# A change to a kernel

A Trainium2 kernel in raw Bass. Each change is traced through the code before it is run; then its result is given, and at the end why.

## The inputs

The reference program's inputs, by name, type and shape:

~~~text
L0_attn_x: float32 [16, 256, 128]
L0_attn_W_el: float32 [128, 24]
L0_attn_b_el: float32 [24]
L0_attn_W_le: float32 [24, 128]
L0_attn_b_le: float32 [128]
L0_ffn_router_w: float32 [64, 128]
L0_ffn_e_bias: float32 [64]
L0_ffn_Wg: float32 [64, 128, 64]
L0_ffn_Wu: float32 [64, 128, 64]
L0_ffn_Wd: float32 [64, 64, 128]
L0_ffn_SWg: float32 [128, 128]
L0_ffn_SWu: float32 [128, 128]
L0_ffn_SWd: float32 [128, 128]
~~~

## The kernel

This version passes the check below. Parts that the changes do not touch are left out, as marked.

~~~python
from contextlib import ExitStack
import concourse.bass as bass
from concourse import mybir
ALU = mybir.AluOpType
ACT = mybir.ActivationFunctionType
AX = mybir.AxisListType
F32 = mybir.dt.float32
F32R = mybir.dt.float32r
BF16 = mybir.dt.bfloat16
I32 = mybir.dt.int32
P = 128
D = 128
CODE = 24
CHECK = 12
NE = 64
NG = 8
GE = NE // NG
TOPG = 4
DI = 64
PAIR = 2
NPAIR = NE // PAIR
SCALE = 2.5
LN_EPS = 1e-5
FD_EPS = 1e-10
SCALES = (2, 4, 8, 16, 32)
BIG = 3.0e38
SIG_HALF = 2.0 ** -24
C_IDENT = 0
C_DFT = 128
C_HB = 256
C_WB = 384
C_TRI = 512
C_IOTA = 576
C_KA = 640
C_KA2 = 641
C_EIDX = 642
C_ONE = 643
C_LX = 644
NCONST = 652
def recurrent_block_kernel(nc, x, const, w_el, wle_pad, bel_col, router_t, e_bias, wgu, wd, shared, out):
    T = x.shape[0]
    NT = T // P
    NCH = 4
    CT = NT // NCH
    QT = NT // 4
    BLK = 512
    TB = BLK // P
    NB = T // BLK
    HALF = T // 2
    HB = HALF // BLK
    ND = 2 * HB
    x_rows = x.rearrange("(p j) e -> p (j e)", j=NT)
    out_rows = out.rearrange("(p j) e -> p (j e)", j=NT)
    coef_dram = nc.dram_tensor("coef_by_expert", [NE, T], F32).ap()
    with ExitStack() as ctx:
        def sb(name, shape, dt=F32):
            return ctx.enter_context(nc.sbuf_tensor(name, shape, dt))
        def sem(name):
            return ctx.enter_context(nc.semaphore(name))
        gu_ps = ctx.enter_context(nc.psum_tensor("gu_ps", [P, 4, BLK], F32))
        y_ps = ctx.enter_context(nc.psum_tensor("y_ps", [P, 4, BLK], F32))
        x_sb = sb("x_sb", [P, NT * D])
        cst = sb("cst", [P, NCONST])
# ... lines 64 to 73 left out
        xh = sb("xh", [P, T], F32R)
        xl = sb("xl", [P, T], F32R)
# ... lines 76 to 83 left out
        dim = sb("dim", [1, 4])
# ... lines 85 to 100 left out
        s_sb = sb("s_sb", [P, NT * D])
# ... lines 102 to 121 left out
        used = sb("used", [P, NCH, NE])
# ... lines 123 to 127 left out
        act_c = sb("act_c", [NE, 1])
        rk = sb("rk", [NE, 6])
        place = sb("place", [NE, NE])
        order = sb("order", [1, NE + 2 * PAIR], I32)
        nact = sb("nact", [1, 1], I32)
        WP = 3 * D
# ... lines 134 to 139 left out
        cb = [sb(f"cb{b}", [P, HALF]) for b in range(2)]
        ones = sb("ones", [P, BLK])
        sg = [sb(f"sg{b}", [P, BLK]) for b in range(2)]
        mt = [sb(f"mt{b}", [P, BLK]) for b in range(2)]
        ht = [sb(f"ht{b}", [P, BLK]) for b in range(2)]
        hh = [sb(f"hh{b}", [P, BLK], F32R) for b in range(2)]
        hl = [sb(f"hl{b}", [P, BLK], F32R) for b in range(2)]
        res = xn[:, 0:HALF]
        gt = xn[:, HALF:T].rearrange("p (b n) -> p b n", n=BLK)
        ident = cst[:, C_IDENT:C_IDENT + P]
# ... lines 150 to 193 left out
        s_ready = sem("s_ready")
        coef_ready = sem("coef_ready")
        coeft_ps_ready = sem("coeft_ps_ready")
        coeft_ready = sem("coeft_ready")
        coeft_out = [sem(f"coeft_out{c}") for c in range(NCH)]
        used_ready = sem("used_ready")
        used_ps_ready = sem("used_ps_ready")
        active_ready = sem("active_ready")
        rank_ps_ready = sem("rank_ps_ready")
        place_ready = sem("place_ready")
        order_ps_ready = sem("order_ps_ready")
        order_ready = sem("order_ready")
        sw_h_ready = sem("sw_h_ready")
        sw_l_ready = sem("sw_l_ready")
        H = []
# ... lines 209 to 211 left out
                "m_ready", "h_ready", "hh_ready", "hl_ready", "down_done", "gt_ready", "gback_ready",
                "gs_ready", "res_ready", "res_out")})
        block = ctx.enter_context(nc.Block())
        def tile(buf, j):
            return buf[:, j * D:(j + 1) * D]
        def blocks_of(h, b):
            return slice(h * HALF + b * BLK, h * HALF + (b + 1) * BLK)
        def pairs(n_active):
            return (n_active + 1) // 2
        @block.sync
        def _(sp):
            sp.dma_start(cst[:, :], const).then_inc(cst_in, 16)
            w = CT * D
            for c in range(NCH):
                sp.dma_start(x_sb[:, c * w:(c + 1) * w], x_rows[:, c * w:(c + 1) * w]).then_inc(x_in[c], 16)
            for dst, src in ((rt_sb, router_t), (wel_sb, w_el), (wle_sb, wle_pad), (bel_sb, bel_col), (sraw, shared)):
                sp.dma_start(dst[:, :], src).then_inc(small_in, 16)
            sp.dma_start(eb_sb[:, :], e_bias.to_broadcast([P, NE])).then_inc(small_in, 16)
            by_tile = coef_dram.rearrange("e (c t a p) -> e c t a p", c=NCH, a=2, p=P)
            for c in range(NCH):
                sp.wait_ge(coeft_ready, c + 1)
                for a in range(2):
                    sp.dma_start(by_tile[:, c, :, a, :],
                                 coef_t[a * NE:(a + 1) * NE, c, :].rearrange("e (t p) -> e t p", p=P)
                                 ).then_inc(coeft_out[c], 16)
            for c in range(NCH):
                sp.wait_ge(coeft_out[c], 32)
            sp.wait_ge(order_ready, 3)
            n_pairs = pairs(sp.value_load(nact[0:1, 0:1], min_val=1, max_val=NE))
            def experts(k):
                return [sp.value_load(order[0:1, bass.ds(PAIR * (k - 1) + m, 1)], min_val=0, max_val=NE - 1)
                        for m in range(PAIR)]
            gate_up = raw[:, 0:2 * D].rearrange("p (what m i) -> p m what i", what=2, m=PAIR)
            def load_weights(h, chosen):
                s = H[h]
                for m, e in enumerate(chosen):
                    pick = bass.ds(e, 1)
                    sp.dma_start(gate_up[:, m], wgu[pick].rearrange("a h w i -> (a h) w i")).then_inc(s["raw_in"], 16)
                    sp.dma_start(raw[m * DI:(m + 1) * DI, 2 * D:3 * D],
                                 wd[pick].rearrange("a i h -> (a i) h")).then_inc(s["raw_in"], 16)
            def load_coefs(h, chosen, b):
                for m, e in enumerate(chosen):
                    sp.dma_start(cb[b][m * DI:(m + 1) * DI, :],
                                 coef_dram[bass.ds(e, 1), h * HALF:(h + 1) * HALF].to_broadcast([DI, HALF])
                                 ).then_inc(H[h][f"cb_in{b}"], 16)
            for h in range(2):
                s = H[h]
                chosen = experts(1)
                if h == 1:
                    o = H[0]
                    sp.wait_ge(o["w_l_ready"], n_pairs + 1)
                load_weights(h, chosen)
                if h == 1:
                    sp.wait_ge(o["h_ready"], (n_pairs + 1) * HB)
                    sp.wait_ge(o["cb_in0"], (n_pairs + 2) // 2 * 32)
                    sp.wait_ge(o["cb_in1"], (n_pairs + 1) // 2 * 32)
                load_coefs(h, chosen, 0)
                def load_next(k, b):
                    chosen = experts(k + 1)
                    sp.wait_ge(s["w_l_ready"], k)
                    load_weights(h, chosen)
                    sp.wait_ge(s["h_ready"], k * HB)
                    load_coefs(h, chosen, b)
                load_next(1, 1)
                with sp.Fori(0, NPAIR // 2) as i:
                    for b in range(2):
                        k = i * 2 + (b + 2)
                        with sp.If(k <= n_pairs):
                            load_next(k, b)
                for g in range(HB):
                    sp.wait_ge(s["res_ready"], g + 1)
                    at = slice((h * HALF // BLK + g) * BLK, (h * HALF // BLK + g + 1) * BLK)
                    sp.dma_start(out_rows[:, at], res[:, g * BLK:(g + 1) * BLK]).then_inc(s["res_out"], 16)
            for h in range(2):
                sp.wait_ge(H[h]["res_out"], 16 * HB)
        @block.tensor
        def _(pe):
            def mm3(out_ap, lhs, rhs, start=True):
                (lh, ll), (rh, rl) = lhs, rhs
                pe.matmul(out_ap, ll, rh, start=start, stop=False, skip_group_check=True)
                pe.matmul(out_ap, lh, rl, start=False, stop=False, skip_group_check=True)
                return pe.matmul(out_ap, lh, rh, start=False, stop=True, skip_group_check=True)
            pe.wait_ge(cst_in, 16)
            def transposes(g):
                pe.wait_ge(xn_ready, g // 2 + 1)
                if g >= 4:
                    pe.wait_ge(xl_ready, g - 3)
                for t in range(TB):
                    last = pe.transpose(gu_ps[:, g % 4, t * P:(t + 1) * P], tile(xn, g * TB + t), ident)
                last.then_inc(xt_ready, 1)
            def logits(g):
                pe.wait_ge(xl_ready, g + 1)
                if g == 0:
                    pe.wait_ge(rt_l_ready, 1)
                for t in range(TB):
                    j = g * TB + t
                    at = j % CT * NE
                    last = mm3(y_ps[:, j // CT, at:at + NE], (tile(xh, j), tile(xl, j)), (rt_h[:, :], rt_l[:, :]))
                last.then_inc(logit_ready, 1)
# ... lines 311 to 315 left out
            misc = gu_ps[:, 3, :]
            pe.wait_ge(xl_ready, NB)
            pe.wait_ge(dim_ready, 1)
            pe.matmul(misc[:, 0:1], cst[0:1, C_ONE:C_ONE + 1].to_broadcast([1, P]), dim[0:1, 3:4], start=True, stop=True).then_inc(dimb_ready, 1)
            pe.wait_ge(dftf_ready, 1)
            pe.matmul(misc[:, 128:256], dft_f[:, :], dft, start=True, stop=True).then_inc(circ_ps_ready, 1)
            pe.wait_ge(circ_ready, 1)
            pe.matmul(misc[:, 256:256 + CODE], circ[:, :], wel_sb[:, :], start=True, stop=True).then_inc(cel_ps_ready, 1)
            pe.wait_ge(cel_l_ready, 1)
            for c in range(2):
# ... lines 326 to 333 left out
            for c in range(2):
                pe.wait_ge(bits_ready, c + 1)
                pe.matmul(gu_ps[:, 2 + c, :], hb_bf[:, :], bits[:, c * BLK:(c + 1) * BLK],
                          start=True, stop=True).then_inc(syn_ps_ready, 1)
            for c in range(2):
                pe.wait_ge(syn_ready, c + 1)
                pe.matmul(gu_ps[:, c, :], wb_bf[:, :], syn[:, c * BLK:(c + 1) * BLK],
                          start=True, stop=True).then_inc(wt_ps_ready, 1)
            pe.wait_ge(circ_l_ready, 1)
            pe.wait_ge(wle_l_ready, 1)
            pe.wait_ge(corr_ready, 2)
            for g in range(NB):
                if g >= 4:
                    pe.wait_ge(s_ready, g - 3)
                for t in range(TB):
                    j = g * TB + t
# ... lines 350 to 361 left out
                    last = pe.transpose(y_ps[:, c, t * P:(t + 1) * P],
                                        coef[:, c % 2, 2 * t:2 * t + 2, :].rearrange("p t e -> p (t e)"), ident)
                last.then_inc(coeft_ps_ready, 1)
            pe.wait_ge(s_ready, NB)
            pe.wait_ge(used_ready, 1)
            for c in range(NCH):
                last = pe.matmul(misc[0:NE, 0:1], used[:, c, :], cst[:, C_ONE:C_ONE + 1], start=(c == 0),
                                 stop=(c == NCH - 1))
            last.then_inc(used_ps_ready, 1)
            pe.wait_ge(active_ready, 1)
            pe.matmul(misc[0:NE, 8:9], cst[0:NE, C_TRI:C_TRI + NE], act_c[:, :], start=True, stop=True)
            pe.matmul(misc[0:NE, 9:10], cst[0:NE, C_ONE:C_ONE + 1].to_broadcast([NE, NE]), act_c[:, :],
                      start=True, stop=True).then_inc(rank_ps_ready, 1)
            pe.wait_ge(place_ready, 1)
            pe.matmul(misc[0:1, 64:64 + NE], cst[0:NE, C_EIDX:C_EIDX + 1], place[:, :],
                      start=True, stop=True).then_inc(order_ps_ready, 1)
            pe.wait_ge(order_ready, 3)
            pe.wait_ge(coeft_ready, NCH)
            pe.wait_ge(sw_l_ready, 1)
            n_pairs = pairs(pe.value_load(nact[0:1, 0:1], min_val=1, max_val=NE))
            S = (sw_h, sw_l)
            W = [(w_h[b], w_l[b]) for b in range(2)]
            def down(h, n, b, w, first):
                s = H[h]
                pe.wait_ge(s["hl_ready"], n + 1)
                wh, wl = (v[:, 2 * D:3 * D] for v in w)
                mm3(y_ps[:, b, :], (wh, wl), (hh[b % 2][:, :], hl[b % 2][:, :]),
                    start=first).then_inc(s["down_done"], 1)
            def pair(h, k, w, before):
                s = H[h]
                for b in range(HB):
                    n = k * HB + b
                    if not isinstance(n, int) or n >= 2:
                        pe.wait_ge(s["m_ready"], n - 1)
                    at = blocks_of(h, b)
                    for what, name in ((0, "g_ready"), (1, "u_ready")):
                        wh, wl = (v[:, what * D:(what + 1) * D] for v in w)
                        mm3(gu_ps[:, 2 * (b % 2) + what, :], (wh, wl), (xh[:, at], xl[:, at])).then_inc(s[name], 1)
                    if b >= 2:
                        down(h, n - 2, b - 2, w, before is None)
                    elif before is not None:
                        down(h, n - 2, b + 2, before, before is S)
            for h in range(2):
                s = H[h]
                if h == 1:
                    pe.wait_ge(H[0]["gs_ready"], HB)
                pair(h, 0, S, None)
                pe.wait_ge(s["w_l_ready"], 1)
                pair(h, 1, W[0], S)
                with pe.Fori(0, NPAIR // 2) as i:
                    for b in range(2):
                        k = i * 2 + (b + 2)
                        with pe.If(k <= n_pairs):
                            pe.wait_ge(s["w_l_ready"], k)
                            pair(h, k, W[1 - b], W[b])
                last_n = n_pairs * HB
                with pe.If((n_pairs % 2) > 0):
                    down(h, last_n + 2, 2, W[0], False)
                    down(h, last_n + 3, 3, W[0], False)
                with pe.Else():
                    down(h, last_n + 2, 2, W[1], False)
                    down(h, last_n + 3, 3, W[1], False)
                for g in range(HB):
                    pe.wait_ge(s["gt_ready"], g + 1)
                    for t in range(TB):
                        last = pe.transpose(gu_ps[:, g, t * P:(t + 1) * P], gt[:, g, t * P:(t + 1) * P], ident)
                    last.then_inc(s["gback_ready"], 1)
        @block.scalar
        def _(act):
            def chain(ins, count):
                ins.then_inc(act_step, 1)
                act.wait_ge(act_step, count)
# ... lines 434 to 441 left out
            for g in range(NB):
                act.wait_ge(xt_ready, g + 1)
                act.activation(xh[:, g * BLK:(g + 1) * BLK], gu_ps[:, g % 4, :], ACT.Copy).then_inc(xh_ready, 1)
            for c in range(NCH):
                act.wait_ge(logit_ready, 2 * c + 2)
# ... lines 447 to 452 left out
            act.wait_ge(circ_ps_ready, 1)
            act.activation(circ[:, :], gu_ps[:, 3, 128:256], ACT.Copy).then_inc(circ_ready, 1)
            act.wait_ge(circ_ready, 1)
            act.activation(circ_h[:, :], circ[:, :], ACT.Copy).then_inc(circ_h_ready, 1)
# ... lines 457 to 461 left out
            for g in range(NB):
                act.wait_ge(s_ps_ready, g + 1)
                act.activation(s_sb[:, g * BLK:(g + 1) * BLK], gu_ps[:, g % 4, :], ACT.Copy).then_inc(s_ready, 1)
            for c in range(NCH):
                act.wait_ge(coeft_ps_ready, c + 1)
                act.activation(coef_t[:, c, :], y_ps[:, c, :], ACT.Copy).then_inc(coeft_ready, 1)
            act.wait_ge(order_ready, 3)
            n_pairs = pairs(act.value_load(nact[0:1, 0:1], min_val=1, max_val=NE))
            def split_high(h, k, b):
                s = H[h]
                act.wait_ge(s["raw_in"], 64 * k)
                act.activation(w_h[b][:, :], raw[:, :], ACT.Copy).then_inc(s["w_h_ready"], 1)
            def high(h, n, b):
                s = H[h]
                act.wait_ge(s["h_ready"], n + 1)
                if not isinstance(n, int) or n >= 2:
                    act.wait_ge(s["down_done"], n - 1)
                act.activation(hh[b % 2][:, :], ht[b % 2][:, :], ACT.Copy).then_inc(s["hh_ready"], 1)
            def pair(h, k, nxt):
                s = H[h]
                for b in range(HB):
                    n = k * HB + b
                    act.wait_ge(s["g_ready"], n + 1)
                    act.activation(sg[b % 2][:, :], gu_ps[:, 2 * (b % 2), :], ACT.Silu).then_inc(s["silu_ready"], 1)
                    if not isinstance(n, int) or n >= 1:
                        high(h, n - 1, (b - 1) % HB)
                    if b == 2:
                        if not isinstance(k, int) or k >= 2:
                            act.wait_ge(s["down_done"], k * HB)
                        split_high(h, k + 1, nxt)
            for h in range(2):
                s = H[h]
                pair(h, 0, 0)
                pair(h, 1, 1)
                with act.Fori(0, NPAIR // 2) as i:
                    for b in range(2):
                        k = i * 2 + (b + 2)
                        with act.If(k <= n_pairs):
                            pair(h, k, b)
                high(h, n_pairs * HB + (HB - 1), HB - 1)
                act.wait_ge(s["down_done"], (n_pairs + 1) * HB)
                for g in range(HB):
                    act.activation(gt[:, g, :], y_ps[:, g, :], ACT.Silu).then_inc(s["gt_ready"], 1)
        @block.vector
        def _(dve):
            steps = [0]
            def then(ins):
                steps[0] += 1
                ins.then_inc(dve_step, 1)
                dve.wait_ge(dve_step, steps[0])
# ... lines 512 to 548 left out
            then(dve.tensor_reduce(mm2[:, 1:2], mm[:, 1, :], AX.X, ALU.min))
            dve.tensor_scalar(mm2[:, 1:2], mm2[:, 1:2], -1.0, None, ALU.mult).then_inc(mm_ready, 1)
            for g in range(NB):
                dve.wait_ge(xh_ready, g + 1)
# ... lines 553 to 565 left out
            for i, sc in enumerate(SCALES):
                then(dve.tensor_scalar(over[0:1, 0:sc * sc], blk[0:1, 0:sc * sc], cnt[0:1, i:i + 1], None, ALU.is_gt))
                then(dve.tensor_reduce(sums[0:1, i:i + 1], over[0:1, 0:sc * sc], AX.X, ALU.add))
            dve.tensor_scalar(sums[0:1, 0:5], sums[0:1, 0:5], 1.0, None, ALU.max).then_inc(cnt_ready, 1)
            dve.wait_ge(ln_ready, 1)
            then(dve.tensor_tensor(sums[0:1, 0:5], cnt[0:1, 0:5], cst[0:1, C_LX:C_LX + 5], ALU.mult))
            then(dve.tensor_reduce(dim[0:1, 0:1], sums[0:1, 0:5], AX.X, ALU.add))
            dve.tensor_scalar(dim[0:1, 3:4], dim[0:1, 0:1], 1.0, 2.0, ALU.max, ALU.min).then_inc(dim_ready, 1)
            dve.wait_ge(dimb_ready, 1)
            then(dve.tensor_copy(dimc[:, :], gu_ps[:, 3, 0:1]))
# ... lines 576 to 591 left out
            dve.tensor_copy(hb_bf[:, :], cst[:, C_HB:C_HB + P]).then_inc(hbwb_ready, 1)
            dve.tensor_copy(wb_bf[:, :], cst[:, C_WB:C_WB + P]).then_inc(hbwb_ready, 1)
            dve.wait_ge(wle_h_ready, 1)
            dve.tensor_tensor(wle_l[:, :], wle_sb[:, :], wle_h[:, :].bitcast(F32), ALU.subtract).then_inc(wle_l_ready, 1)
            dve.wait_ge(sw_h_ready, 1)
            dve.tensor_tensor(sw_l[:, :], sraw[:, :], sw_h[:, :].bitcast(F32), ALU.subtract).then_inc(sw_l_ready, 1)
            dve.wait_ge(circ_h_ready, 1)
            dve.tensor_tensor(circ_l[:, :], circ[:, :], circ_h[:, :].bitcast(F32), ALU.subtract).then_inc(circ_l_ready, 1)
# ... lines 600 to 605 left out
            for c in range(2):
                dve.wait_ge(lat_ready, c + 1)
                dve.tensor_scalar(bits[:, c * BLK:(c + 1) * BLK], gu_ps[:, c, :], bel_sb[:, 0:1], SIG_HALF,
                                  ALU.add, ALU.is_gt).then_inc(bits_ready, 1)
            for c in range(2):
                dve.wait_ge(syn_ps_ready, c + 1)
                dve.tensor_scalar(syn[:, c * BLK:(c + 1) * BLK], gu_ps[:, 2 + c, :], 0.5, None, ALU.is_gt)\
                   .then_inc(syn_ready, 1)
            for c in range(2):
                at = slice(c * BLK, (c + 1) * BLK)
                dve.wait_ge(wt_ps_ready, c + 1)
                then(dve.scalar_tensor_tensor(pat[:, at], gu_ps[:, c, :], 3.5, syn[:, at], ALU.is_le, ALU.mult))
                dve.tensor_tensor(corr[:, at], bits[:, at], pat[:, at], ALU.not_equal).then_inc(corr_ready, 1)
            for c in range(NCH):
                sc = score[:, c * CT:(c + 1) * CT, :]
# ... lines 621 to 659 left out
                dve.tensor_tensor(coef[:, c % 2, :, :], wsel[:, :, :],
                                  winv[:, :].unsqueeze(2).to_broadcast([P, CT, NE]), ALU.mult).then_inc(coef_ready, 1)
            dve.tensor_scalar(used[:, :, :], anyc[:, :, :], -BIG, None, ALU.is_equal).then_inc(used_ready, 1)
            misc = gu_ps[:, 3, :]
            dve.wait_ge(used_ps_ready, 1)
            dve.tensor_scalar(act_c[:, :], misc[0:NE, 0:1], 0.5, None, ALU.is_gt).then_inc(active_ready, 1)
            dve.wait_ge(rank_ps_ready, 1)
            then(dve.tensor_copy(rk[:, 0:2], misc[0:NE, 8:10]))
            then(dve.tensor_tensor(rk[:, 2:3], rk[:, 1:2], rk[:, 0:1], ALU.subtract))
            then(dve.tensor_tensor(rk[:, 2:3], rk[:, 2:3], cst[0:NE, C_EIDX:C_EIDX + 1], ALU.add))
            then(dve.tensor_tensor(rk[:, 3:4], rk[:, 0:1], rk[:, 2:3], ALU.subtract))
            then(dve.tensor_tensor(rk[:, 3:4], rk[:, 3:4], act_c[:, :], ALU.mult))
            then(dve.tensor_tensor(rk[:, 4:5], rk[:, 3:4], rk[:, 2:3], ALU.add))
            dve.tensor_scalar(place[:, :], cst[0:NE, C_IOTA:C_IOTA + NE], rk[:, 4:5], None, ALU.is_equal)\
               .then_inc(place_ready, 1)
            dve.tensor_copy(nact[:, :], rk[0:1, 1:2]).then_inc(order_ready, 1)
            dve.wait_ge(order_ps_ready, 1)
            dve.tensor_copy(order[0:1, 0:NE], misc[0:1, 64:64 + NE]).then_inc(order_ready, 1)
            dve.wait_ge(order_ready, 2)
            dve.tensor_copy(dim[0:1, 1:2], dim[0:1, 0:1]).then_inc(order_ready, 1)
            dve.wait_ge(order_ready, 3)
            n_pairs = pairs(dve.value_load(nact[0:1, 0:1], min_val=1, max_val=NE))
            def split_low(h, k, b):
                s = H[h]
                dve.wait_ge(s["w_h_ready"], k)
                dve.tensor_tensor(w_l[b][:, :], raw[:, :], w_h[b][:, :].bitcast(F32), ALU.subtract)\
                   .then_inc(s["w_l_ready"], 1)
            def low(h, n, b):
                s = H[h]
                dve.wait_ge(s["hh_ready"], n + 1)
                dve.tensor_tensor(hl[b % 2][:, :], ht[b % 2][:, :], hh[b % 2][:, :].bitcast(F32), ALU.subtract)\
                   .then_inc(s["hl_ready"], 1)
            def pair(h, k, nxt):
                s = H[h]
                for b in range(HB):
                    n = k * HB + b
                    dve.wait_ge(s["silu_ready"], n + 1)
                    dve.wait_ge(s["u_ready"], n + 1)
                    if not isinstance(n, int) or n >= 2:
                        dve.wait_ge(s["h_ready"], n - 1)
                    dve.tensor_tensor(mt[b % 2][:, :], gu_ps[:, 2 * (b % 2) + 1, :], sg[b % 2][:, :], ALU.mult)\
                       .then_inc(s["m_ready"], 1)
                    if not isinstance(n, int) or n >= 1:
                        low(h, n - 1, (b - 1) % HB)
                    if b == 2:
                        split_low(h, k + 1, nxt)
            for h in range(2):
                s = H[h]
                pair(h, 0, 0)
                pair(h, 1, 1)
                with dve.Fori(0, NPAIR // 2) as i:
                    for b in range(2):
                        k = i * 2 + (b + 2)
                        with dve.If(k <= n_pairs):
                            pair(h, k, b)
                low(h, n_pairs * HB + (HB - 1), HB - 1)
                for g in range(HB):
                    at = slice(g * BLK, (g + 1) * BLK)
                    of = slice(h * HALF + g * BLK, h * HALF + (g + 1) * BLK)
                    dve.wait_ge(s["gback_ready"], g + 1)
                    if h == 1:
                        dve.wait_ge(H[0]["res_out"], 16 * HB)
                    dve.tensor_tensor(res[:, at], gu_ps[:, g, :], s_sb[:, of], ALU.mult).then_inc(s["gs_ready"], 1)
                    dve.wait_ge(s["gs_ready"], g + 1)
                    dve.tensor_tensor(res[:, at], res[:, at], x_sb[:, of], ALU.add).then_inc(s["res_ready"], 1)
        @block.gpsimd
        def _(pool):
            pool.memset(ones[:, :], 1.0).then_inc(pool_step, 1)
            pool.wait_ge(pool_step, 1)
            pool.wait_ge(mm_ready, 1)
            pool.partition_all_reduce(mmr[:, :], mm2[:, :], P, bass.bass_isa.ReduceOp.max).then_inc(mmr_ready, 1)
            pool.wait_ge(order_ready, 3)
            n_pairs = pairs(pool.value_load(nact[0:1, 0:1], min_val=1, max_val=NE))
            def pair(h, k, b_cb):
                s = H[h]
                for b in range(HB):
                    n = k * HB + b
                    pool.wait_ge(s["m_ready"], n + 1)
                    if not isinstance(n, int) or n >= 2:
                        pool.wait_ge(s["hl_ready"], n - 1)
                    if b_cb is None:
                        pool.tensor_tensor(ht[b % 2][:, :], mt[b % 2][:, :], ones[:, :], ALU.mult)\
                            .then_inc(s["h_ready"], 1)
                    else:
                        pool.tensor_tensor(ht[b % 2][:, :], mt[b % 2][:, :], cb[b_cb][:, b * BLK:(b + 1) * BLK],
                                           ALU.mult).then_inc(s["h_ready"], 1)
            for h in range(2):
                s = H[h]
                if h == 1:
                    pool.wait_ge(H[0]["hl_ready"], (n_pairs + 1) * HB)
                pair(h, 0, None)
                pool.wait_ge(s["cb_in0"], 32)
                pair(h, 1, 0)
                with pool.Fori(0, NPAIR // 2) as i:
                    for b in range(2):
                        k = i * 2 + (b + 2)
                        with pool.If(k <= n_pairs):
                            pool.wait_ge(s[f"cb_in{1 - b}"], i * 32 + 32 * (b + 1))
                            pair(h, k, 1 - b)
def _constants():
# ... lines 760 to 788 left out
def kernel(L0_attn_x, L0_attn_W_el, L0_attn_b_el, L0_attn_W_le, L0_attn_b_le, L0_ffn_router_w, L0_ffn_e_bias,
# ... lines 790 to 814 left out
    args = {n: nc.dram_tensor(f"in_{n}", a.shape, mybir.dt.from_np(a.dtype), kind="ExternalInput").ap()
            for n, a in arrays.items()}
    out = nc.dram_tensor("out_y", arrays["x"].shape, F32, kind="ExternalOutput").ap()
# ... lines 818 to 821 left out
~~~

## The check

Each version is built for the chip and then run in the instruction-level simulator with its race detector on. The run must end, and the outputs must be finite and agree with the reference within bounds. A version can fail by a data race, a semaphore race, a deadlock, NaN or inf, wrong values, a read of memory that it has not written, or a refusal by the build. The simulator fills memory that was never written with NaN and refuses most reads of bytes that still belong to an earlier tile. The race detector takes semaphore waits and drains, with what follows from them, as order. Queue order serves between TensorE's matmuls and transposes, except in the row-tile case below; on another engine it does not order a compute instruction's write after an earlier compute instruction's read, whatever the distance. It also counts as data races, when nothing orders them, two engines on one PSUM bank and 32-partition quadrant, reads included; two matmuls from different row tiles of one tiling mode into one bank and quadrant; and two Pool instructions in which different Q7 cores both read or both write the same 16 partitions, the cores being counted from each operand's start partition. A wait on an engine's compute instruction covers its earlier compute instructions. Most reads of SBUF or PSUM bytes last written under another tensor's name are refused, padding included.

## Change 1, to the kernel above

~~~diff
--- before.py
+++ after.py
@@ -212,6 +212,7 @@
                 "m_ready", "h_ready", "hh_ready", "hl_ready", "down_done", "gt_ready", "gback_ready",
                 "gs_ready", "res_ready", "res_out")})
         block = ctx.enter_context(nc.Block())
+        listing = y_ps[:, 3, :]
         def tile(buf, j):
             return buf[:, j * D:(j + 1) * D]
         def blocks_of(h, b):
@@ -236,7 +237,7 @@
                                  ).then_inc(coeft_out[c], 16)
             for c in range(NCH):
                 sp.wait_ge(coeft_out[c], 32)
-            sp.wait_ge(order_ready, 3)
+            sp.wait_ge(order_ready, 2)
             n_pairs = pairs(sp.value_load(nact[0:1, 0:1], min_val=1, max_val=NE))
             def experts(k):
                 return [sp.value_load(order[0:1, bass.ds(PAIR * (k - 1) + m, 1)], min_val=0, max_val=NE - 1)
@@ -254,6 +255,11 @@
                     sp.dma_start(cb[b][m * DI:(m + 1) * DI, :],
                                  coef_dram[bass.ds(e, 1), h * HALF:(h + 1) * HALF].to_broadcast([DI, HALF])
                                  ).then_inc(H[h][f"cb_in{b}"], 16)
+            def store_results(h):
+                for g in range(HB):
+                    sp.wait_ge(H[h]["res_ready"], g + 1)
+                    at = slice(h * HALF + g * BLK, h * HALF + (g + 1) * BLK)
+                    sp.dma_start(out_rows[:, at], res[:, g * BLK:(g + 1) * BLK]).then_inc(H[h]["res_out"], 16)
             for h in range(2):
                 s = H[h]
                 chosen = experts(1)
@@ -266,6 +272,8 @@
                     sp.wait_ge(o["cb_in0"], (n_pairs + 2) // 2 * 32)
                     sp.wait_ge(o["cb_in1"], (n_pairs + 1) // 2 * 32)
                 load_coefs(h, chosen, 0)
+                if h == 1:
+                    store_results(0)
                 def load_next(k, b):
                     chosen = experts(k + 1)
                     sp.wait_ge(s["w_l_ready"], k)
@@ -278,10 +286,7 @@
                         k = i * 2 + (b + 2)
                         with sp.If(k <= n_pairs):
                             load_next(k, b)
-                for g in range(HB):
-                    sp.wait_ge(s["res_ready"], g + 1)
-                    at = slice((h * HALF // BLK + g) * BLK, (h * HALF // BLK + g + 1) * BLK)
-                    sp.dma_start(out_rows[:, at], res[:, g * BLK:(g + 1) * BLK]).then_inc(s["res_out"], 16)
+            store_results(1)
             for h in range(2):
                 sp.wait_ge(H[h]["res_out"], 16 * HB)
         @block.tensor
@@ -362,50 +367,61 @@
                     last = pe.transpose(y_ps[:, c, t * P:(t + 1) * P],
                                         coef[:, c % 2, 2 * t:2 * t + 2, :].rearrange("p t e -> p (t e)"), ident)
                 last.then_inc(coeft_ps_ready, 1)
-            pe.wait_ge(s_ready, NB)
-            pe.wait_ge(used_ready, 1)
-            for c in range(NCH):
-                last = pe.matmul(misc[0:NE, 0:1], used[:, c, :], cst[:, C_ONE:C_ONE + 1], start=(c == 0),
-                                 stop=(c == NCH - 1))
-            last.then_inc(used_ps_ready, 1)
-            pe.wait_ge(active_ready, 1)
-            pe.matmul(misc[0:NE, 8:9], cst[0:NE, C_TRI:C_TRI + NE], act_c[:, :], start=True, stop=True)
-            pe.matmul(misc[0:NE, 9:10], cst[0:NE, C_ONE:C_ONE + 1].to_broadcast([NE, NE]), act_c[:, :],
-                      start=True, stop=True).then_inc(rank_ps_ready, 1)
-            pe.wait_ge(place_ready, 1)
-            pe.matmul(misc[0:1, 64:64 + NE], cst[0:NE, C_EIDX:C_EIDX + 1], place[:, :],
-                      start=True, stop=True).then_inc(order_ps_ready, 1)
-            pe.wait_ge(order_ready, 3)
-            pe.wait_ge(coeft_ready, NCH)
-            pe.wait_ge(sw_l_ready, 1)
-            n_pairs = pairs(pe.value_load(nact[0:1, 0:1], min_val=1, max_val=NE))
             S = (sw_h, sw_l)
             W = [(w_h[b], w_l[b]) for b in range(2)]
+            def count_uses():
+                pe.wait_ge(coeft_ready, NCH)
+                pe.wait_ge(used_ready, 1)
+                for c in range(NCH):
+                    last = pe.matmul(listing[0:NE, 0:1], used[:, c, :], cst[:, C_ONE:C_ONE + 1], start=(c == 0),
+                                     stop=(c == NCH - 1))
+                last.then_inc(used_ps_ready, 1)
+            def rank():
+                pe.wait_ge(active_ready, 1)
+                pe.matmul(listing[0:NE, 8:9], cst[0:NE, C_TRI:C_TRI + NE], act_c[:, :], start=True, stop=True)
+                pe.matmul(listing[0:NE, 9:10], cst[0:NE, C_ONE:C_ONE + 1].to_broadcast([NE, NE]), act_c[:, :],
+                          start=True, stop=True).then_inc(rank_ps_ready, 1)
+            def list_experts():
+                pe.wait_ge(place_ready, 1)
+                pe.matmul(listing[0:1, 64:64 + NE], cst[0:NE, C_EIDX:C_EIDX + 1], place[:, :],
+                          start=True, stop=True).then_inc(order_ps_ready, 1)
             def down(h, n, b, w, first):
                 s = H[h]
                 pe.wait_ge(s["hl_ready"], n + 1)
+                if first and h == 1:
+                    pe.wait_ge(H[0]["gs_ready"], b + 1)
                 wh, wl = (v[:, 2 * D:3 * D] for v in w)
                 mm3(y_ps[:, b, :], (wh, wl), (hh[b % 2][:, :], hl[b % 2][:, :]),
                     start=first).then_inc(s["down_done"], 1)
+            def gate_up(h, n, b, w):
+                s = H[h]
+                if not isinstance(n, int) or n >= 2:
+                    pe.wait_ge(s["m_ready"], n - 1)
+                at = blocks_of(h, b)
+                for what, name in ((0, "g_ready"), (1, "u_ready")):
+                    wh, wl = (v[:, what * D:(what + 1) * D] for v in w)
+                    mm3(gu_ps[:, 2 * (b % 2) + what, :], (wh, wl), (xh[:, at], xl[:, at])).then_inc(s[name], 1)
             def pair(h, k, w, before):
-                s = H[h]
                 for b in range(HB):
                     n = k * HB + b
-                    if not isinstance(n, int) or n >= 2:
-                        pe.wait_ge(s["m_ready"], n - 1)
-                    at = blocks_of(h, b)
-                    for what, name in ((0, "g_ready"), (1, "u_ready")):
-                        wh, wl = (v[:, what * D:(what + 1) * D] for v in w)
-                        mm3(gu_ps[:, 2 * (b % 2) + what, :], (wh, wl), (xh[:, at], xl[:, at])).then_inc(s[name], 1)
+                    gate_up(h, n, b, w)
                     if b >= 2:
-                        down(h, n - 2, b - 2, w, before is None)
-                    elif before is not None:
+                        down(h, n - 2, b - 2, w, False)
+                    else:
                         down(h, n - 2, b + 2, before, before is S)
-            for h in range(2):
-                s = H[h]
-                if h == 1:
-                    pe.wait_ge(H[0]["gs_ready"], HB)
-                pair(h, 0, S, None)
+            def down_last(h, b):
+                n = n_pairs * HB + b
+                with pe.If((n_pairs % 2) > 0):
+                    down(h, n, b, W[0], False)
+                with pe.Else():
+                    down(h, n, b, W[1], False)
+            def turn_back(h, g):
+                pe.wait_ge(H[h]["gt_ready"], g + 1)
+                for t in range(TB):
+                    last = pe.transpose(y_ps[:, g, t * P:(t + 1) * P], gt[:, g, t * P:(t + 1) * P], ident)
+                last.then_inc(H[h]["gback_ready"], 1)
+            def rest_of_half(h):
+                s = H[h]
                 pe.wait_ge(s["w_l_ready"], 1)
                 pair(h, 1, W[0], S)
                 with pe.Fori(0, NPAIR // 2) as i:
@@ -414,18 +430,41 @@
                         with pe.If(k <= n_pairs):
                             pe.wait_ge(s["w_l_ready"], k)
                             pair(h, k, W[1 - b], W[b])
-                last_n = n_pairs * HB
-                with pe.If((n_pairs % 2) > 0):
-                    down(h, last_n + 2, 2, W[0], False)
-                    down(h, last_n + 3, 3, W[0], False)
-                with pe.Else():
-                    down(h, last_n + 2, 2, W[1], False)
-                    down(h, last_n + 3, 3, W[1], False)
-                for g in range(HB):
-                    pe.wait_ge(s["gt_ready"], g + 1)
-                    for t in range(TB):
-                        last = pe.transpose(gu_ps[:, g, t * P:(t + 1) * P], gt[:, g, t * P:(t + 1) * P], ident)
-                    last.then_inc(s["gback_ready"], 1)
+            pe.wait_ge(sw_l_ready, 1)
+            pe.wait_ge(s_ready, NB)
+            count_uses()
+            gate_up(0, 0, 0, S)
+            rank()
+            gate_up(0, 1, 1, S)
+            list_experts()
+            gate_up(0, 2, 2, S)
+            down(0, 0, 0, S, True)
+            gate_up(0, 3, 3, S)
+            pe.wait_ge(order_ready, 2)
+            down(0, 1, 1, S, True)
+            n_pairs = pairs(pe.value_load(nact[0:1, 0:1], min_val=1, max_val=NE))
+            rest_of_half(0)
+            last_n = n_pairs * HB
+            pe.wait_ge(H[0]["m_ready"], last_n + 3)
+            gate_up(1, 0, 0, S)
+            down_last(0, 2)
+            pe.wait_ge(H[0]["m_ready"], last_n + 4)
+            gate_up(1, 1, 1, S)
+            down_last(0, 3)
+            turn_back(0, 0)
+            turn_back(0, 1)
+            gate_up(1, 2, 2, S)
+            turn_back(0, 2)
+            down(1, 0, 0, S, True)
+            gate_up(1, 3, 3, S)
+            turn_back(0, 3)
+            down(1, 1, 1, S, True)
+            rest_of_half(1)
+            down_last(1, 2)
+            turn_back(1, 0)
+            down_last(1, 3)
+            for g in range(1, HB):
+                turn_back(1, g)
         @block.scalar
         def _(act):
             def chain(ins, count):
@@ -465,43 +504,72 @@
             for c in range(NCH):
                 act.wait_ge(coeft_ps_ready, c + 1)
                 act.activation(coef_t[:, c, :], y_ps[:, c, :], ACT.Copy).then_inc(coeft_ready, 1)
-            act.wait_ge(order_ready, 3)
-            n_pairs = pairs(act.value_load(nact[0:1, 0:1], min_val=1, max_val=NE))
             def split_high(h, k, b):
                 s = H[h]
                 act.wait_ge(s["raw_in"], 64 * k)
                 act.activation(w_h[b][:, :], raw[:, :], ACT.Copy).then_inc(s["w_h_ready"], 1)
             def high(h, n, b):
                 s = H[h]
+                if isinstance(n, int) and n < 2:
+                    if h == 1:
+                        act.wait_ge(H[0]["down_done"], last_n + (n + 3))
+                else:
+                    act.wait_ge(s["down_done"], n - 1)
                 act.wait_ge(s["h_ready"], n + 1)
-                if not isinstance(n, int) or n >= 2:
-                    act.wait_ge(s["down_done"], n - 1)
                 act.activation(hh[b % 2][:, :], ht[b % 2][:, :], ACT.Copy).then_inc(s["hh_ready"], 1)
+            def silu(h, n, b):
+                s = H[h]
+                act.wait_ge(s["g_ready"], n + 1)
+                act.activation(sg[b % 2][:, :], gu_ps[:, 2 * (b % 2), :], ACT.Silu).then_inc(s["silu_ready"], 1)
             def pair(h, k, nxt):
-                s = H[h]
                 for b in range(HB):
                     n = k * HB + b
-                    act.wait_ge(s["g_ready"], n + 1)
-                    act.activation(sg[b % 2][:, :], gu_ps[:, 2 * (b % 2), :], ACT.Silu).then_inc(s["silu_ready"], 1)
-                    if not isinstance(n, int) or n >= 1:
-                        high(h, n - 1, (b - 1) % HB)
+                    silu(h, n, b)
+                    high(h, n - 1, (b - 1) % HB)
                     if b == 2:
                         if not isinstance(k, int) or k >= 2:
-                            act.wait_ge(s["down_done"], k * HB)
+                            act.wait_ge(H[h]["down_done"], k * HB)
                         split_high(h, k + 1, nxt)
-            for h in range(2):
-                s = H[h]
-                pair(h, 0, 0)
+            def activate(h, g):
+                act.wait_ge(H[h]["down_done"], last_n + (g + 1))
+                act.activation(gt[:, g, :], y_ps[:, g, :], ACT.Silu).then_inc(H[h]["gt_ready"], 1)
+            def rest_of_half(h):
                 pair(h, 1, 1)
                 with act.Fori(0, NPAIR // 2) as i:
                     for b in range(2):
                         k = i * 2 + (b + 2)
                         with act.If(k <= n_pairs):
                             pair(h, k, b)
-                high(h, n_pairs * HB + (HB - 1), HB - 1)
-                act.wait_ge(s["down_done"], (n_pairs + 1) * HB)
-                for g in range(HB):
-                    act.activation(gt[:, g, :], y_ps[:, g, :], ACT.Silu).then_inc(s["gt_ready"], 1)
+            silu(0, 0, 0)
+            silu(0, 1, 1)
+            high(0, 0, 0)
+            silu(0, 2, 2)
+            high(0, 1, 1)
+            silu(0, 3, 3)
+            high(0, 2, 2)
+            split_high(0, 1, 0)
+            act.wait_ge(order_ready, 2)
+            n_pairs = pairs(act.value_load(nact[0:1, 0:1], min_val=1, max_val=NE))
+            last_n = n_pairs * HB
+            rest_of_half(0)
+            silu(1, 0, 0)
+            high(0, last_n + 3, 3)
+            activate(0, 0)
+            activate(0, 1)
+            silu(1, 1, 1)
+            high(1, 0, 0)
+            activate(0, 2)
+            activate(0, 3)
+            silu(1, 2, 2)
+            high(1, 1, 1)
+            split_high(1, 1, 0)
+            silu(1, 3, 3)
+            high(1, 2, 2)
+            rest_of_half(1)
+            activate(1, 0)
+            high(1, last_n + 3, 3)
+            for g in range(1, HB):
+                activate(1, g)
         @block.vector
         def _(dve):
             steps = [0]
@@ -660,11 +728,10 @@
                 dve.tensor_tensor(coef[:, c % 2, :, :], wsel[:, :, :],
                                   winv[:, :].unsqueeze(2).to_broadcast([P, CT, NE]), ALU.mult).then_inc(coef_ready, 1)
             dve.tensor_scalar(used[:, :, :], anyc[:, :, :], -BIG, None, ALU.is_equal).then_inc(used_ready, 1)
-            misc = gu_ps[:, 3, :]
             dve.wait_ge(used_ps_ready, 1)
-            dve.tensor_scalar(act_c[:, :], misc[0:NE, 0:1], 0.5, None, ALU.is_gt).then_inc(active_ready, 1)
+            dve.tensor_scalar(act_c[:, :], listing[0:NE, 0:1], 0.5, None, ALU.is_gt).then_inc(active_ready, 1)
             dve.wait_ge(rank_ps_ready, 1)
-            then(dve.tensor_copy(rk[:, 0:2], misc[0:NE, 8:10]))
+            then(dve.tensor_copy(rk[:, 0:2], listing[0:NE, 8:10]))
             then(dve.tensor_tensor(rk[:, 2:3], rk[:, 1:2], rk[:, 0:1], ALU.subtract))
             then(dve.tensor_tensor(rk[:, 2:3], rk[:, 2:3], cst[0:NE, C_EIDX:C_EIDX + 1], ALU.add))
             then(dve.tensor_tensor(rk[:, 3:4], rk[:, 0:1], rk[:, 2:3], ALU.subtract))
@@ -674,11 +741,7 @@
                .then_inc(place_ready, 1)
             dve.tensor_copy(nact[:, :], rk[0:1, 1:2]).then_inc(order_ready, 1)
             dve.wait_ge(order_ps_ready, 1)
-            dve.tensor_copy(order[0:1, 0:NE], misc[0:1, 64:64 + NE]).then_inc(order_ready, 1)
-            dve.wait_ge(order_ready, 2)
-            dve.tensor_copy(dim[0:1, 1:2], dim[0:1, 0:1]).then_inc(order_ready, 1)
-            dve.wait_ge(order_ready, 3)
-            n_pairs = pairs(dve.value_load(nact[0:1, 0:1], min_val=1, max_val=NE))
+            dve.tensor_copy(order[0:1, 0:NE], listing[0:1, 64:64 + NE]).then_inc(order_ready, 1)
             def split_low(h, k, b):
                 s = H[h]
                 dve.wait_ge(s["w_h_ready"], k)
@@ -689,65 +752,102 @@
                 dve.wait_ge(s["hh_ready"], n + 1)
                 dve.tensor_tensor(hl[b % 2][:, :], ht[b % 2][:, :], hh[b % 2][:, :].bitcast(F32), ALU.subtract)\
                    .then_inc(s["hl_ready"], 1)
-            def pair(h, k, nxt):
-                s = H[h]
+            def times_up(h, n, b):
+                s = H[h]
+                if isinstance(n, int) and n < 2:
+                    if h == 1:
+                        dve.wait_ge(H[0]["h_ready"], last_n + (n + 3))
+                else:
+                    dve.wait_ge(s["h_ready"], n - 1)
+                dve.wait_ge(s["silu_ready"], n + 1)
+                dve.wait_ge(s["u_ready"], n + 1)
+                dve.tensor_tensor(mt[b % 2][:, :], gu_ps[:, 2 * (b % 2) + 1, :], sg[b % 2][:, :], ALU.mult)\
+                   .then_inc(s["m_ready"], 1)
+            def pair(h, k, nxt, after=None):
                 for b in range(HB):
                     n = k * HB + b
-                    dve.wait_ge(s["silu_ready"], n + 1)
-                    dve.wait_ge(s["u_ready"], n + 1)
-                    if not isinstance(n, int) or n >= 2:
-                        dve.wait_ge(s["h_ready"], n - 1)
-                    dve.tensor_tensor(mt[b % 2][:, :], gu_ps[:, 2 * (b % 2) + 1, :], sg[b % 2][:, :], ALU.mult)\
-                       .then_inc(s["m_ready"], 1)
-                    if not isinstance(n, int) or n >= 1:
-                        low(h, n - 1, (b - 1) % HB)
+                    times_up(h, n, b)
+                    low(h, n - 1, (b - 1) % HB)
                     if b == 2:
                         split_low(h, k + 1, nxt)
-            for h in range(2):
-                s = H[h]
-                pair(h, 0, 0)
-                pair(h, 1, 1)
+                    if after is not None:
+                        after(b)
+            def scale_code(h, g):
+                if h == 1 and g == 0:
+                    dve.wait_ge(H[0]["res_out"], 16 * HB)
+                dve.wait_ge(H[h]["gback_ready"], g + 1)
+                dve.tensor_tensor(res[:, g * BLK:(g + 1) * BLK], y_ps[:, g, :], s_sb[:, blocks_of(h, g)], ALU.mult)\
+                   .then_inc(H[h]["gs_ready"], 1)
+            def add_input(h, g):
+                at = slice(g * BLK, (g + 1) * BLK)
+                dve.wait_ge(H[h]["gs_ready"], g + 1)
+                dve.tensor_tensor(res[:, at], res[:, at], x_sb[:, blocks_of(h, g)], ALU.add)\
+                   .then_inc(H[h]["res_ready"], 1)
+            def rest_of_half(h, after=None):
+                pair(h, 1, 1, after)
                 with dve.Fori(0, NPAIR // 2) as i:
                     for b in range(2):
                         k = i * 2 + (b + 2)
                         with dve.If(k <= n_pairs):
                             pair(h, k, b)
-                low(h, n_pairs * HB + (HB - 1), HB - 1)
-                for g in range(HB):
-                    at = slice(g * BLK, (g + 1) * BLK)
-                    of = slice(h * HALF + g * BLK, h * HALF + (g + 1) * BLK)
-                    dve.wait_ge(s["gback_ready"], g + 1)
-                    if h == 1:
-                        dve.wait_ge(H[0]["res_out"], 16 * HB)
-                    dve.tensor_tensor(res[:, at], gu_ps[:, g, :], s_sb[:, of], ALU.mult).then_inc(s["gs_ready"], 1)
-                    dve.wait_ge(s["gs_ready"], g + 1)
-                    dve.tensor_tensor(res[:, at], res[:, at], x_sb[:, of], ALU.add).then_inc(s["res_ready"], 1)
+            times_up(0, 0, 0)
+            times_up(0, 1, 1)
+            low(0, 0, 0)
+            times_up(0, 2, 2)
+            low(0, 1, 1)
+            times_up(0, 3, 3)
+            low(0, 2, 2)
+            split_low(0, 1, 0)
+            dve.wait_ge(order_ready, 2)
+            n_pairs = pairs(dve.value_load(nact[0:1, 0:1], min_val=1, max_val=NE))
+            last_n = n_pairs * HB
+            rest_of_half(0)
+            times_up(1, 0, 0)
+            low(0, last_n + 3, 3)
+            times_up(1, 1, 1)
+            low(1, 0, 0)
+            scale_code(0, 0)
+            scale_code(0, 1)
+            times_up(1, 2, 2)
+            low(1, 1, 1)
+            scale_code(0, 2)
+            split_low(1, 1, 0)
+            times_up(1, 3, 3)
+            low(1, 2, 2)
+            scale_code(0, 3)
+            rest_of_half(1, lambda b: add_input(0, b))
+            scale_code(1, 0)
+            low(1, last_n + 3, 3)
+            add_input(1, 0)
+            for g in range(1, HB):
+                scale_code(1, g)
+                add_input(1, g)
         @block.gpsimd
         def _(pool):
             pool.memset(ones[:, :], 1.0).then_inc(pool_step, 1)
             pool.wait_ge(pool_step, 1)
             pool.wait_ge(mm_ready, 1)
             pool.partition_all_reduce(mmr[:, :], mm2[:, :], P, bass.bass_isa.ReduceOp.max).then_inc(mmr_ready, 1)
-            pool.wait_ge(order_ready, 3)
-            n_pairs = pairs(pool.value_load(nact[0:1, 0:1], min_val=1, max_val=NE))
+            def weigh(h, n, b, b_cb):
+                s = H[h]
+                if isinstance(n, int) and n < 2:
+                    if h == 1:
+                        pool.wait_ge(H[0]["hl_ready"], last_n + (n + 3))
+                else:
+                    pool.wait_ge(s["hl_ready"], n - 1)
+                pool.wait_ge(s["m_ready"], n + 1)
+                by = ones[:, :] if b_cb is None else cb[b_cb][:, b * BLK:(b + 1) * BLK]
+                pool.tensor_tensor(ht[b % 2][:, :], mt[b % 2][:, :], by, ALU.mult).then_inc(s["h_ready"], 1)
             def pair(h, k, b_cb):
-                s = H[h]
                 for b in range(HB):
-                    n = k * HB + b
-                    pool.wait_ge(s["m_ready"], n + 1)
-                    if not isinstance(n, int) or n >= 2:
-                        pool.wait_ge(s["hl_ready"], n - 1)
-                    if b_cb is None:
-                        pool.tensor_tensor(ht[b % 2][:, :], mt[b % 2][:, :], ones[:, :], ALU.mult)\
-                            .then_inc(s["h_ready"], 1)
-                    else:
-                        pool.tensor_tensor(ht[b % 2][:, :], mt[b % 2][:, :], cb[b_cb][:, b * BLK:(b + 1) * BLK],
-                                           ALU.mult).then_inc(s["h_ready"], 1)
+                    weigh(h, k * HB + b, b, b_cb)
             for h in range(2):
                 s = H[h]
-                if h == 1:
-                    pool.wait_ge(H[0]["hl_ready"], (n_pairs + 1) * HB)
                 pair(h, 0, None)
+                if h == 0:
+                    pool.wait_ge(order_ready, 2)
+                    n_pairs = pairs(pool.value_load(nact[0:1, 0:1], min_val=1, max_val=NE))
+                    last_n = n_pairs * HB
                 pool.wait_ge(s["cb_in0"], 32)
                 pair(h, 1, 0)
                 with pool.Fori(0, NPAIR // 2) as i:
~~~

### Trace

1. Hunks in order.
 - `listing = y_ps[:, 3, :]`: a new name for y_ps bank 3.
 - SP: `order_ready` threshold 3 becomes 2; new `store_results(h)`; half 0's stores move into half 1, after `load_coefs(h, chosen, 0)` and before `load_next`; half 1's stores go after the loop.
 - PE: counting, ranking and listing move from gu_ps bank 3 to y_ps bank 3 and interleave with `gate_up(0, 0..3)`; half 1's first gate/up blocks interleave with half 0's last downs; transposes back go to y_ps instead of gu_ps.
 - ACT: `silu`, `high`, `activate` are peeled and interleaved across halves.
 - DVE: the dummy `dim` copy goes; `times_up`, `scale_code`, `add_input` are new; `pair` takes `after`; half 0's `add_input` calls run inside half 1's pair 1.
 - Pool: `weigh`; the `order_ready` wait moves behind pair 0 of half 0.

2. Is the threshold 2 enough? DVE increments `order_ready` at the `nact` copy and at the `order` copy, so 2 covers both. The removed third increment wrote only `dim[0:1, 1:2]`. `n_pairs` reads `nact`, `experts` reads `order`; both are complete. Columns 64 to 67 of `order` are initialised, if anywhere, in lines left out, and that reach is unchanged.

3. Listing in y_ps bank 3. Earlier user: ACT's `coef_t[:, c, :]` copy from `y_ps[:, c, :]`. `count_uses` has `pe.wait_ge(coeft_ready, NCH)`, so all four reads are done. `rank` waits `active_ready` (DVE read done) and `list_experts` waits `place_ready` (the rk copy is done). The next writer of bank 3 is `down(0, 3, 3, S, True)` in `pair(0, 1, ...)`, after `pe.wait_ge(order_ready, 2)`, which follows the `order` copy. `down(0,0,0)` and `down(0,1,1)` use banks 0 and 1. No bank conflict.

4. gu_ps at the opening. `pe.wait_ge(s_ready, NB)` covers ACT's last reads, and PE waited `corr_ready` 2 for DVE's. `gate_up(0,0,0)` fills banks 0 and 1, `gate_up(0,1,1)` banks 2 and 3, `gate_up(0,2,2)` waits `m_ready` 1, which follows both the Silu and the multiply of n=0. DVE reaches `times_up(0,0,0)` only after `order_ps_ready`; PE issues `list_experts` after `gate_up(0,1,1)`, which has no `m_ready` wait. So no cycle here. ACT blocks in `split_high(0,1,0)` on `raw_in` 64, which SP supplies after `order_ready` 2. DVE has incremented that before its first `times_up`, so the wait is served.

5. Half 0 body. Pool writes `ht` for n≥2 after `hl_ready` n-1, DVE writes `mt` after `h_ready` n-1, ACT writes `hh` after `down_done` n-1. With n=4 these are 3 each, meaning block 2 of the same parity is finished. The loop's k=2 trip overwrites `w_h[0]` after `down_done` 8, the end of pair 1, W[0]'s last use. Closed as far as half 0 is concerned.

6. Boundary between halves, with L = n_pairs*4. PE waits `m_ready` L+3, runs `gate_up(1,0,0)`, then `down_last(0,2)` needing `hl_ready` L+3. DVE has done `low` for L+2 inside the last pair. ACT does `silu(1,0,0)`, then `high(0, L+3, 3)`, waiting `down_done` L+2. DVE does `times_up(1,0,0)`, waiting `h_ready` L+3, then `low(0, L+3, 3)`. PE then passes `m_ready` L+4, `gate_up(1,1,1)` and `down_last(0,3)`. All progress.

7. Transposes back: `activate(0,g)` waits `down_done` L+g+1 and reads bank g; PE `turn_back(0,g)` waits `gt_ready` g+1 and overwrites that bank; `scale_code(0,g)` waits `gback_ready` g+1; `down(1,g,g,S,True)` waits `gs_ready` g+1. Order within each bank is complete. `gate_up(1,2,2)` needs `m_ready` 1 of half 1, from `times_up(1,0,0)`, already issued. `turn_back(0,2)` needs `activate(0,2)`, which follows `high(1,0,0)`; that needs Pool's `weigh(1,0,...)`, which waits half 0's `hl_ready` L+3. Served.

8. First split of half 1. SP at h=1 waits `w_l_ready` of half 0 at n_pairs+1 and loads raw: two experts, two DMAs each, 16 per DMA, so `raw_in` of half 1 becomes 64. SP then waits `h_ready` (n_pairs+1)*4 and the cb counts, and issues `load_coefs(1, chosen, 0)`. `split_high(1,1,0)` needs 64: met. The old contents of `w_h[0]` are free because ACT passed `activate(0,3)` (`down_done` L+4), and DVE's last `split_low` is covered by SP's `w_l_ready` wait through `raw_in`.

9. What does SP do next? `if h == 1: store_results(0)`, which runs `sp.wait_ge(H[h]["res_ready"], g + 1)` for g = 0..3 in program order. SP cannot reach `load_next(1, 1)`, and so cannot issue half 1's second `load_weights`, until half 0's `res_ready` is 4. Who makes it 4? Only `add_input(0, g)`, called through `rest_of_half(1, lambda b: add_input(0, b))` in `pair(1, 1, 1, after)`.

10. Run that pair by hand.
 - b=0: `times_up(1,4,0)`, `low(1,3,3)`, `after(0)` gives `res_ready` 1.
 - b=1: `times_up(1,5,1)`, `low(1,4,0)`, `after(1)` gives 2.
 - b=2: `times_up(1,6,2)`, `low(1,5,1)`, then `if b == 2: split_low(h, k + 1, nxt)`, i.e. `split_low(1,2,1)`, and only then `after(b)`.
 So `add_input(0,2)` and `add_input(0,3)` lie behind `split_low(1,2,1)`.

11. Can `split_low(1,2,1)` start? It does `dve.wait_ge(s["w_h_ready"], 2)`. The second increment comes from ACT's `split_high(1,2,1)` at b=2 of its pair 1, which does `act.wait_ge(s["raw_in"], 64 * k)` with k=2: 128. Half 1's `raw_in` stands at 64. The other 64 come from `load_weights` in `load_next(1, 1)`, behind `store_results(0)`. SP is at g=2 of it, waiting `res_ready` ≥ 3, which is `add_input(0,2)`.

12. Does anything break that ring? `raw_in` is per half (`H[h]`), so half 0's increments do not count. No other engine increments half 0's `res_ready`. DVE runs its stream in order. The ring does not depend on n_pairs: pair 1 always runs, outside any `If`. SP stores blocks 0 and 1, then waits for 3; DVE waits for ACT, ACT for SP. It closes on every schedule.

13. Does an earlier fault come first? `res` writes in `scale_code(0,g)` and `add_input` are ordered by `gs_ready`, and each store follows its `res_ready`. Half 0's `res` and `gt` alias xn, whose transposes finished long before. The operands are legal: Pool touches only SBUF, and DVE takes one PSUM input per instruction. On DVE, neighbouring writes of `res` cover different blocks. Pool's moved `order_ready` wait precedes its first use of `n_pairs`. Nothing earlier fails.

14. Weighing: the single fault found is the cycle SP (`res_ready` ≥ 3) → DVE (`w_h_ready` ≥ 2) → ACT (`raw_in` ≥ 128) → SP. It is certain and met in half 1, pair 1, block 2. The forecast is a run that never ends.

Verdict before the run: it deadlocks (chance of passing: 2 in 100).

### Result

The version deadlocked.

~~~text
DeadlockException: Deadlock detected!
simulate(): machine quiescent with 10 timeline(s) still parked — deadlock:
  Core 0: DVE waits for ACT, ACT waits for SP, SP waits for DVE.
  The program has branches, so an instruction said to be still to come may never run.
  Core 0: DVE is stuck at I-2828 (TensorTensor, kernel.py:748): w_h_ready_1 (Sem184) is 1 and must be >= 2. ACT I-1864 (Activation, kernel.py:510) would add 1, but ACT is stuck at it; 2 more instructions would add to it.
  Core 0: ACT is stuck at I-1864 (Activation, kernel.py:510): raw_in_1 (Sem181) is 64 and must be >= 128. SP I-445 (DMACopy, kernel.py:250) would add 16, but comes 9 instructions after I-419, where SP is stuck; 11 more instructions would add to it.
  Core 0: SP is stuck at I-419 (DMACopy, kernel.py:262): res_ready_0 (Sem179) is 2 and must be >= 3. DVE I-2830 (TensorTensor, kernel.py:784) would add 1, but comes 1 instruction after I-2828, where DVE is stuck; 1 more instruction would add to it.
  Core 0: PE is stuck at I-3295 (FusedRegOps, just before kernel.py:296): w_l_ready_1 (Sem185) is 1 and must be >= 2. DVE I-2828 (TensorTensor, kernel.py:748) would add 1, but DVE is stuck at 
~~~

## Trying a fix

Steps 9 to 12 found it: `res_ready_0` 2 of 3 is SP in `store_results(0)`, `w_h_ready_1` 1 of 2 is DVE in `split_low(1,2,1)`, `raw_in_1` 64 of 128 is ACT. The repair is to issue `load_next(1, 1)` first; hoisting `after(b)` alone leaves block 3 behind.

~~~diff
--- before.py
+++ after.py
@@ -273,6 +273,4 @@
                     sp.wait_ge(o["cb_in1"], (n_pairs + 1) // 2 * 32)
                 load_coefs(h, chosen, 0)
-                if h == 1:
-                    store_results(0)
                 def load_next(k, b):
                     chosen = experts(k + 1)
@@ -282,4 +280,6 @@
                     load_coefs(h, chosen, b)
                 load_next(1, 1)
+                if h == 1:
+                    store_results(0)
                 with sp.Fori(0, NPAIR // 2) as i:
                     for b in range(2):
~~~

`load_next(1, 1)` needs only `w_l_ready` 1 and `h_ready` 4 of half 1, both from pair 0, so `raw_in` reaches 128 and all four `add_input(0, g)` calls can follow. The stores still precede the loop, and `scale_code(1, 0)` keeps its `res_out` wait of 64. Buffer reuse keeps its waits. The remaining risk is a race or a second cycle in the tail of half 1, which the stopped run never reached; a recount finds neither. Chance of passing: 90 in 100.

The patched version passed the check.

The run confirms that the patched version ends with right values and that the tail of half 1 holds no further fault the check can see; it was not run on a chip. The patch cures the fault. Half 0's stores still precede the loop but now also wait for half 1's `w_l_ready` 1 and `h_ready` 4. DVE could be mended instead, by calling `add_input(0, 2)` and `add_input(0, 3)` before `split_low(1, 2, 1)`.

## Why change 1 failed

The deciding rule comes from the code: each engine passes its waits in program order, and only the increments that the program contains exist. Before the change, DVE finished half 0's additions before starting half 1, and SP stored them before loading half 1. A chip would hang as well (not run): the waits are the program's own, and the Trainium skill's "Debugging Trainium Hangs" lists unsatisfiable semaphore waits as a cause of hangs.

The trace in hindsight. The forecast was right, by the right cause; steps 9 to 12 decided it.

Step 13 is false in "neighbouring writes of `res` cover different blocks". At the end of half 1, for g from 1 to 3, `scale_code(1, g)` is followed directly by `add_input(1, g)` on the same block. The wait for `gs_ready` g + 1 orders them, so its conclusion holds.

Step 2 left the contents of `order` columns 64 to 67 to lines left out. The patched version passed, so the check found no other fault in the handover between the halves or in the tail of half 1.

To carry over. When an engine issues stores ahead of later loads, and the work that the stores wait for is moved later in another engine's program, follow each store's wait to its producer and check that nothing in front of that producer needs, directly or through other engines, the loads behind the stores.
